# A change to a kernel

A Trainium2 kernel in Tile. Each change is traced through the code before it is run; then its result is given, and at the end why.

## The inputs

The reference program's inputs, by name, type and shape:

~~~text
x: float32 [32, 100, 256]
ctx_1024: float32 [32, 361, 256]
L0_attn_Wq: float32 [256, 256]
L0_attn_Wk: float32 [256, 256]
L0_attn_Wv: float32 [256, 256]
L0_attn_Wo: float32 [256, 256]
L0_xattn_Wq: float32 [256, 256]
L0_xattn_bq: float32 [256]
L0_xattn_Wk: float32 [256, 256]
L0_xattn_bk: float32 [256]
L0_xattn_Wv: float32 [256, 256]
L0_xattn_bv: float32 [256]
L0_xattn_Wo: float32 [256, 256]
L0_xattn_bo: float32 [256]
L0_ffn_norm_gamma: float32 [256]
L0_ffn_slot_norm_gamma: float32 [256]
L0_ffn_slot_embeds: float32 [8, 128, 256]
L0_ffn_w1: float32 [8, 256, 1024]
L0_ffn_b1: float32 [8, 1024]
L0_ffn_w2: float32 [8, 1024, 256]
L0_ffn_b2: float32 [8, 256]
~~~

## The kernel

This version passes the check below. Parts that the changes do not touch are left out, as marked.

~~~python
from contextlib import ExitStack
import concourse.bass as bass
import concourse.tile as tile
from concourse import mybir
from concourse.masks import make_causal_mask, make_identity
from concourse._compat import with_exitstack
F32 = mybir.dt.float32
AF = mybir.ActivationFunctionType
ALU = mybir.AluOpType
# ... lines 10 to 16 stand in the diff
LN_EPS = 1e-5
@with_exitstack
def decoder_layer(ctx: ExitStack, tc: tile.TileContext, a: dict, out: bass.AP):
    nc = tc.nc
    x, cx = a["x"], a["ctx_1024"]
    B, S, D = x.shape
    SK = cx.shape[1]
    NE, NS, _ = a["L0_ffn_slot_embeds"].shape
    HID = a["L0_ffn_w1"].shape[2]
    ND = D // P
    NHC = HID // P
# ... lines 28 to 33 stand in the diff
    HG = 4
    NQ = 4
    KC = [(k, min(P, SK - k)) for k in range(0, SK, P)]
    NKF = SK // P
    def pool(name, bufs, **kw):
        return ctx.enter_context(tc.tile_pool(name=name, bufs=bufs, **kw))
    const = pool("const", 1)
    stat = pool("stat", 4)
# ... lines 42 to 49 stand in the diff
            n *= d
        pe["t"] += COL * passes * n / share
    def matmul(out, lhsT, rhs, share=1, **kw):
        tc.keep_in_program_order(nc.tensor.matmul(out, lhsT=lhsT, rhs=rhs, **kw))
        spend(rhs, 2, share)
# ... lines 55 to 65 stand in the diff
    nc.gpsimd.memset(mhalf, -0.5)
    NB1 = NE * NHC
    NROW = NB1 + 4 * ND
    cols = const.tile([P, NROW], F32, name="cols")
    gg = const.tile([P, ND], F32, name="gg")
    snT = const.tile([P, ND, NE * NS], F32, name="snT")
    BQ, BK, NGM, SGM = NB1, NB1 + ND, NB1 + 2 * ND, NB1 + 3 * ND
    half = const.tile([P, 2], F32, name="half")
# ... lines 74 to 80 stand in the diff
    spad = const.tile([S, NH, 32], F32, name="spad")
    wT = {}
    raws = {}
    def padded(t):
# ... lines 85 to 104 stand in the diff
        raws[nm] = raw
    def turn_raw(nm):
        raw = raws.pop(nm)
        ps = bank(f"ps{nm}")
        pv = ps.rearrange("p (c o) -> p c o", c=ND)
        for oc in range(ND):
            for dc in range(ND):
                transpose(
                    pv[:, dc, oc * P : (oc + 1) * P], raw[:, oc, dc * P : (dc + 1) * P], ident
                )
        w = const.tile([P, ND, D], F32, name=f"wT{nm}")
        nc.vector.tensor_copy(w, pv)
        wT[nm] = w
# ... lines 118 to 127 stand in the diff
            (0, a["L0_ffn_b1"].rearrange("e (c p) -> (e c) p", p=P)),
            (NGM, a["L0_ffn_norm_gamma"].rearrange("(c p) -> c p", p=P)),
            (SGM, a["L0_ffn_slot_norm_gamma"].rearrange("(c p) -> c p", p=P)),
        ):
            nc.scalar.dma_start(out=rows[r0 : r0 + src.shape[0], :], in_=src)
        for nm in ("Wk", "Wq", "Wv", "Wo"):
            w = const.tile([P, ND, D], F32, name=f"xw{nm}")
# ... lines 135 to 140 left out
        se = wpool.tile([P, NE, D], F32, tag="w1", name="se")
# ... lines 142 to 146 left out
        for base, cm, step in ((0, 1, -DK), (DK - 1, -1, DK)):
# ... lines 148 to 159 left out
    def turn_rows(rows):
        ps = bank("ps_cols")
        transpose(ps[:, :NROW], rows, ident[:NROW, :NROW])
        nc.vector.tensor_copy(cols, ps[:, :NROW])
        nc.vector.tensor_tensor(
            gg, cols[:, NGM : NGM + ND], cols[:, SGM : SGM + ND], ALU.mult
        )
# ... lines 167 to 173 stand in the diff
        nc.gpsimd.tensor_tensor(rn, n2, mhalf[:, :NE], ALU.pow)
        for e in range(NE):
# ... lines 176 to 181 stand in the diff
                for e in range(e0, e0 + 4):
                    transpose(
                        ps[:, (e - e0) * NS : (e - e0 + 1) * NS],
                        se[:, e, dc * P : (dc + 1) * P],
                        ident,
                    )
                nc.vector.tensor_scalar(
# ... lines 189 to 298 stand in the diff
            hs = slice(t * HPC, (t + 1) * HPC)
            nc.vector.tensor_tensor(
                p[:, hs, :].rearrange("n (q h) k -> n q h k", q=2),
                sc[:S, 2 * t : 2 * t + 2, : HG * S].rearrange("n q (h k) -> n q h k", h=HG),
                causal.unsqueeze(1).unsqueeze(1).to_broadcast([S, 2, HG, S]),
                ALU.add,
            )
            nc.vector.tensor_reduce(nmax[:, hs], p[:, hs, :], axis=AX.X, op=ALU.max)
# ... lines 307 to 312 left out
        rinv = spool.tile([S, NH], F32, tag="rinv", name="rinv")
        nc.vector.reciprocal(
            rinv.rearrange("n (c q r) -> n q c r", q=NQ, r=2),
            sums.rearrange("n (q c r) -> n q c r", q=NQ, r=2),
        )
        return p, widened(rinv)
    def self_turn(p):
        pTs = []
        for q in range(NQ):
            ps = bank("ps_pT")
            for i in range(HG):
# ... lines 324 to 363 stand in the diff
                transpose(
                    ps[:, k0 : k0 + n], c_sb[:n, i, dc * P : (dc + 1) * P], ident[:n, :n]
# ... lines 366 to 374 stand in the diff
                matmul(
                    ps[:, :SK], lhsT=wT["xWk"][:, dc, oc * P : (oc + 1) * P], rhs=cT[:, dc, :],
                    start=(dc == 0), stop=(dc == ND - 1),
                )
            nc.scalar.activation(
# ... lines 380 to 387 stand in the diff
                matmul(
                    ps[:n, :D], lhsT=cT[:, dc, k0 : k0 + n], rhs=wT["xWv"][:, dc, :],
                    start=(dc == 0), stop=(dc == ND - 1),
# ... lines 391 to 418 stand in the diff
        nc.vector.tensor_reduce(m, sc[:S, :, :SK], axis=AX.X, op=ALU.max, negate=True)
        for q in range(NQ):
            nc.scalar.activation(
                p[:, q, :], sc[:S, q, :SK], AF.Exp, bias=nmax[:, c, q, r : r + 1],
                accum_out=sums[:, c, q, r : r + 1],
            )
        return p
# ... lines 426 to 437 stand in the diff
                nc.vector.tensor_copy(pT[:n], ps[:n, : HG * S])
            pTs.append(pT)
            yield after(0)
        return pTs
    def cross_values(c, halves, rb, oT):
        av = bank("ps_xav")
        for r, pTs in enumerate(halves):
            for ci, (k0, n) in enumerate(KC):
                for q in range(NQ):
                    matmul(
                        av[q * 32 : (q + 1) * 32, :S],
                        lhsT=vpad[:n, ci, c * HPC + 2 * q + r, :],
                        rhs=pTs[ci][:n, q * S : (q + 1) * S],
# ... lines 451 to 574 stand in the diff
        w2 = wpool.tile([P, NHC, D], F32, tag="w2", name="w2")
        nc.sync.dma_start(out=w2, in_=a["L0_ffn_w2"][e].rearrange("(c p) d -> p c d", p=P))
        b2 = wpool.tile([P, D], F32, tag="b2", name="b2", bufs=2)
# ... lines 578 to 607 stand in the diff
        for e in range(NE):
# ... lines 609 to 615 stand in the diff
            nc.vector.tensor_reduce(
                k.mx[:, e, :], ps[:, :nt].rearrange("m (b n) -> m b n", b=nb),
                axis=AX.X, op=ALU.max,
            )
            yield after(0)
# ... lines 621 to 663 stand in the diff
        dT = wk.tile([P, GM, S], F32, tag="dT", name="dT")[:, :nb]
        nc.vector.tensor_tensor(
            dT, lt3, k.mx[:, e, :].unsqueeze(2).to_broadcast([P, nb, S]), ALU.subtract
        )
        cT = wk.tile([P, NTM], F32, tag="cT", name="cT", bufs=3)[:, : k.nt]
        nc.gpsimd.tensor_tensor(cT, k.lt[e], k.nmB, ALU.add)
        nc.scalar.activation(dT, dT, AF.Exp)
# ... lines 671 to 673 left out
        ri = stat.tile([P, GM], F32, tag="ri", name="ri")[:, :nb]
        nc.vector.reciprocal(ri, sm)
        nc.gpsimd.tensor_tensor(dT, dT, ri.unsqueeze(2).to_broadcast([P, nb, S]), ALU.mult)
        yield after(6)
        pd = bank("pd")
        for b in range(nb):
            transpose(pd[:S, b * NS : (b + 1) * NS], dT[:, b, :], ident)
# ... lines 681 to 687 stand in the diff
                matmul(
                    sl[:, b * NS : (b + 1) * NS],
                    lhsT=k.xn[:, b, dc * P : (dc + 1) * P],
                    rhs=disp[:, b * NS : (b + 1) * NS],
                    start=True, stop=True,
                )
            nc.vector.tensor_scalar(
                slT[:, dc, :], sl[:, : nb * NS], cols[:, NGM + dc : NGM + dc + 1], None, ALU.mult
            )
# ... lines 697 to 702 stand in the diff
        n = k.nb * NS
        hT = []
        for hc in range(NHC):
            ph_ = ps_b.tile([P, GM * NS], F32, tag="big", name="ph")
            for dc in range(ND):
                matmul(
                    ph_[:, :n], lhsT=w1[:, dc, hc * P : (hc + 1) * P], rhs=slT[:, dc, :],
                    start=(dc == 0), stop=(dc == ND - 1),
# ... lines 711 to 717 stand in the diff
            hT.append(h)
            between(True)
        for b0 in range(0, k.nb, 2):
            m = min(2, k.nb - b0)
            po = ps_b.tile([P, 2, D], F32, tag="big", name="pe")
            for i in range(m):
                sl = slice((b0 + i) * NS, (b0 + i + 1) * NS)
# ... lines 725 to 734 left out
            def combine(b0=b0, m=m, eo=eo):
# ... lines 736 to 747 left out
                if e == NE - 1:
                    bs = slice(b0, b0 + m)
                    nc.sync.dma_start(
                        out=out[FIRST[g] + b0 : FIRST[g] + b0 + m].rearrange("b n d -> n b d"),
                        in_=xg[g][:, bs],
                    )
# ... lines 754 to 788 stand in the diff
        routing = None
        def clear(exps, first):
            if exps is None or SIZES[g] < GM:
                return True
            if first:
                return left[True] * col <= exps[0]
            return left[False] * 2 * COL * D + 2 >= exps[1] - 2
# ... lines 796 to 821 stand in the diff
_INS = [
    "x", "ctx_1024",
# ... lines 824 to 830 left out
def _rope_table(n):
    import numpy as np
    half = DK // 2
# ... lines 834 to 838 left out
    scale = np.float32(DK**-0.5)
# ... lines 840 to 863 left out
~~~

## The check

Each version is built for the chip and then run in the instruction-level simulator with its race detector on. The run must end, and the outputs must be finite and agree with the reference within bounds. A version can fail by a data race, a semaphore race, a deadlock, NaN or inf, wrong values, a read of memory that it has not written, or a refusal by the build. The simulator fills memory that was never written with NaN and refuses most reads of bytes that still belong to an earlier tile. Tile gives a tile its slot at its first write; tiles of one tag take their slots in the order in which the code first writes them, while other ready work may be reordered; a deadlock over slots is found when the kernel is built.

## Change 1, to the kernel above

~~~diff
--- before.py
+++ after.py
@@ -10,7 +10,7 @@
 AX = mybir.AxisListType
 PSUM = bass.MemoryType.PSUM
 P = 128
-SIZES = (1, 2, 2, 3, 4, 4, 4, 4, 4, 4)
+SIZES = (1, 3, 4, 4, 4, 4, 4, 4, 4)
 NH = 16
 DK = 16
 MASKED = -1e30
@@ -28,6 +28,7 @@
     NG = len(SIZES)
     assert sum(SIZES) == B
     FIRST = [sum(SIZES[:g]) for g in range(NG)]
+    WHERE = [(g, b) for g in range(NG) for b in range(SIZES[g])]
     GM = max(SIZES)
     NTM = GM * S
     HPC = P // DK
@@ -42,8 +43,17 @@
     ps_s = pool("ps_s", 1, space=PSUM)
     ps_m = pool("ps_m", 2, space=PSUM)
     ps_b = pool("ps_b", 2, space=PSUM)
+    xpool = pool("xpool", 3)
+    one = pool("one", 1)
+    two = pool("two", 2)
+    xpTp = pool("xpTp", 9)
+    spool = pool("spool", 2)
+    wpool = pool("expw", 1)
+    ltp = pool("ltp", 9)
+    ep = pool("ep", 2)
+    wk = pool("wk", 2)
     COL = 0.00084
-    pe = {"t": 0.0, "free": [0.0, 0.0]}
+    pe = {"t": 0.0, "free": [0.0, 0.0], "scores": 0.0, "stretch": 1.0}
     def spend(ap, passes, share):
         n = 1
         for d in ap.shape[1:]:
@@ -55,11 +65,40 @@
     def transpose(out, in_, identity):
         tc.keep_in_program_order(nc.tensor.transpose(out, in_, identity))
         spend(identity, 1, 1)
-    def bank(name, drain=2.2):
+    def bank(name, drain=2.4):
         pe["free"] = [pe["free"][1], max(pe["free"][0], pe["t"]) + drain]
         return ps_m.tile([P, 512], F32, tag="mm", name=name)
-    def after(us, exps=None):
-        return pe["t"] + us, exps
+    def after(us, when=None):
+        return pe["t"] + us * pe["stretch"], None, when
+    def scores_after(t, begin, end):
+        return max(t, pe["scores"]), (begin, end), None
+    def score_banks(name, held):
+        pe["scores"] = pe["t"] + held * pe["stretch"]
+        return ps_s.tile([P, NQ, 512], F32, tag="sc", name=name)
+    class Steps:
+        def __init__(self, it):
+            self.it, self.need, self.result = it, (0.0, None, None), None
+        def blocked(self):
+            return self.it is None or (self.need[2] is not None and not self.need[2]())
+        def time(self):
+            t = max(self.need[0], pe["free"][0])
+            return max(t, pe["scores"]) if self.need[1] else t
+        def fits(self):
+            return not self.blocked() and pe["t"] >= self.time()
+        def step(self):
+            try:
+                self.need = next(self.it)
+            except StopIteration as end:
+                self.it, self.result = None, end.value
+    def drive(goal, *others):
+        while goal.it:
+            open_ = [s for s in (goal, *others) if not s.blocked()]
+            ready = [s for s in open_ if s.fits()]
+            if ready:
+                ready[0].step()
+            else:
+                pe["t"] = min(s.time() for s in open_)
+        return goal.result
     ident = const.tile([P, P], F32, name="ident")
     make_identity(nc, ident)
     mhalf = const.tile([P, NE], F32, name="mhalf")
@@ -74,7 +113,7 @@
     qhalf = const.tile([P, 2], F32, name="qhalf")
     bvB = const.tile([P, D], F32, name="bvB")
     boB = const.tile([P, D], F32, name="boB")
-    rope = const.tile([P, 4, S], F32, name="rope")
+    rope = const.tile([P, 2, 2, S], F32, name="rope")
     causal = const.tile([S, S], F32, name="causal")
     ones = const.tile([S, P], F32, name="ones")
     vpad = const.tile([P, len(KC), NH, 32], F32, name="vpad")
@@ -85,20 +124,8 @@
         return t.rearrange("k (m r) (u d) -> k m (r u) d", r=2, d=DK)[:, :, 0::3, :]
     def pairs(t):
         return t.rearrange("k (m r d) -> k m r d", r=2, d=DK)
-    xpool = pool("xpool", 3)
-    tokp = pool("tokp", 3)
-    featp = pool("featp", 2)
-    headp = pool("headp", 1)
-    seqp = pool("seqp", 2)
-    w400 = pool("w400", 10)
-    spool = pool("spool", 2)
-    wpool = pool("expw", 1)
-    ltp = pool("ltp", 9)
-    ep = pool("ep", 2)
-    wk = pool("wk", 2)
-    xg = {}
     def load_raw(nm):
-        raw = wk.tile([P, ND, D], F32, tag="hT", name=f"raw{nm}", bufs=9)
+        raw = wk.tile([P, ND, D], F32, tag="hT", name=f"raw{nm}", bufs=NHC)
         nc.scalar.dma_start(
             out=raw, in_=a[f"L0_attn_{nm}"].rearrange("(c p) d -> p c d", p=P)
         )
@@ -118,10 +145,10 @@
     def load_constants():
         load_raw("Wk")
         load_raw("Wq")
-        nc.scalar.dma_start(out=rope, in_=a["rope"])
+        nc.scalar.dma_start(out=rope, in_=a["rope"].rearrange("p (m f) n -> p m f n", f=2))
         load_raw("Wv")
         load_raw("Wo")
-        rows = w400.tile([P, NTM], F32, tag="w", name="rows")[:NROW, :P]
+        rows = one.tile([P, P], F32, name="rows")[:NROW]
         for r0, src in (
             (BQ, a["L0_xattn_bq"].rearrange("(c p) -> c p", p=P)),
             (BK, a["L0_xattn_bk"].rearrange("(c p) -> c p", p=P)),
@@ -167,7 +194,7 @@
     def slots(se):
         n2 = stat.tile([P, NE], F32, name="n2", bufs=1)
         for e in range(NE):
-            sq = w400.tile([P, NTM], F32, tag="w", name="sq")
+            sq = xpTp.tile([P, HG * S], F32, tag="xpT", name="sq")
             nc.scalar.activation(sq[:, :D], se[:, e, :], AF.Square, accum_out=n2[:, e : e + 1])
         nc.vector.tensor_scalar(n2, n2, 1e-24, None, ALU.max)
         rn = stat.tile([P, NE], F32, name="rn", bufs=1)
@@ -176,6 +203,7 @@
             nc.vector.tensor_scalar(
                 se[:, e, :], se[:, e, :], rn[:, e : e + 1], float(D) ** 0.5, ALU.mult, ALU.mult
             )
+        yield after(10)
         for dc in range(ND):
             for e0 in range(0, NE, 4):
                 ps = bank("ps_sn")
@@ -189,110 +217,118 @@
                     snT[:, dc, e0 * NS : (e0 + 4) * NS], ps, gg[:, dc : dc + 1], None, ALU.mult
                 )
                 yield after(0)
+    xg = {}
     def load_x(g):
-        if g < NG:
+        if g < NG and g not in xg:
             t = xpool.tile([S, GM, D], F32, tag="x", name="x")[:, : SIZES[g]]
             nc.sync.dma_start(
                 out=t, in_=x[FIRST[g] : FIRST[g] + SIZES[g]].rearrange("b n d -> n b d")
             )
             xg[g] = t
-    def layer_stats(src, n, count):
-        st = stat.tile([n, GM, 6], F32, tag="bnst", name="bnst")
-        mv = stat.tile([n, GM, 2], F32, tag="bnmv", name="bnmv")[:, :count]
-        for i in range(count):
-            nc.vector.bn_stats(out=st[:, i, :], in_=src[:, i, :])
-            nc.vector.bn_aggr(out=mv[:, i, :], in_=st[:, i, :])
-        ve = stat.tile([n, GM], F32, tag="ve", name="ve")[:, :count]
-        nc.vector.tensor_scalar(ve, mv[:, :, 1], LN_EPS, None, ALU.add)
-        rstd = stat.tile([n, GM], F32, tag="rstd", name="rstd")[:, :count]
-        nc.gpsimd.tensor_tensor(rstd, ve, mhalf[:n, :count], ALU.pow)
+    def residual(b):
+        g, i = WHERE[b]
+        return xg[g][:, i, :]
+    def layer_stats(src):
+        st = stat.tile([S, 6], F32, tag="bnst", name="bnst")
+        nc.vector.bn_stats(out=st, in_=src)
+        mv = stat.tile([S, 2], F32, tag="bnmv", name="bnmv")
+        nc.vector.bn_aggr(out=mv, in_=st)
+        ve = stat.tile([S, 1], F32, tag="ve", name="ve")
+        nc.vector.tensor_scalar(ve, mv[:, 1:2], LN_EPS, None, ALU.add)
+        rstd = stat.tile([S, 1], F32, tag="rstd", name="rstd")
+        nc.gpsimd.tensor_tensor(rstd, ve, mhalf[:S, :1], ALU.pow)
         return mv, rstd
-    def transposed(xh):
-        nb = xh.shape[1]
-        xhT = featp.tile([P, ND, NTM], F32, tag="xhT", name="xhT")[:, :, : nb * S]
+    def layer_norm(b):
+        mv, rstd = layer_stats(residual(b))
+        xh = two.tile([S, D], F32, tag="xh", name="xh")
+        nc.vector.tensor_scalar(
+            xh, residual(b), mv[:, 0:1], rstd, ALU.subtract, ALU.mult
+        )
+        return xh
+    def transposed(xh, xhT):
+        ps = bank("ps_xhT")
         for dc in range(ND):
-            ps = bank("ps_xhT")
-            for b in range(nb):
-                transpose(
-                    ps[:, b * S : (b + 1) * S], xh[:, b, dc * P : (dc + 1) * P], ident[:S, :S]
-                )
-            nc.scalar.copy(xhT[:, dc, :], ps[:, : nb * S])
-            yield after(0)
+            transpose(
+                ps[:, dc * S : (dc + 1) * S], xh[:, dc * P : (dc + 1) * P], ident[:S, :S]
+            )
+        nc.scalar.copy(xhT, ps[:, : ND * S].rearrange("p (c n) -> p c n", c=ND))
+    def turned(b):
+        xh = layer_norm(b)
+        yield after(4)
+        xhT = two.tile([P, ND, S], F32, tag="xhT", name="xhT", bufs=3)
+        transposed(xh, xhT)
+        yield after(1.5)
         return xhT
-    def layer_norm(src):
-        nb = src.shape[1]
-        mv, rstd = layer_stats(src, S, nb)
-        xh = tokp.tile([S, GM, D], F32, tag="tok", name="xh")[:, :nb]
-        for b in range(nb):
-            nc.vector.tensor_scalar(
-                xh[:, b, :], src[:, b, :], mv[:, b, 0:1], rstd[:, b : b + 1],
-                ALU.subtract, ALU.mult,
-            )
-        return xh
     def widened(rinv):
         heads = rinv.shape[1]
-        wide = spool.tile([S, NH, DK], F32, tag="wide", name="wide")[:, :heads]
+        wide = two.tile([S, NH, DK], F32, tag="wide", name="wide")[:, :heads]
         nc.vector.tensor_copy(wide, rinv.unsqueeze(2).to_broadcast([S, heads, DK]))
         return wide.rearrange("n h d -> n (h d)")
     def spread(wide):
+        n = wide.shape[1] // P
         ps = bank("ps_rb")
-        transpose(ps[:, :S], wide, ident[:S, :S])
-        rb = spool.tile([P, S], F32, tag="rb", name="rb", bufs=3)
-        nc.scalar.copy(rb, ps[:, :S])
+        for c in range(n):
+            transpose(ps[:, c * S : (c + 1) * S], wide[:, c * P : (c + 1) * P], ident[:S, :S])
+        rb = two.tile([P, ND * S], F32, tag="rb", name="rb")[:, : n * S]
+        nc.scalar.copy(rb, ps[:, : n * S])
         return rb
-    def project_out(g, b, oT, w):
+    def project_out(b, oT, w):
         po = bank("ps_o")
         for dc in range(ND):
             matmul(
                 po[:S, :D], lhsT=oT[:, dc, :], rhs=w[:, dc, :],
                 start=(dc == 0), stop=(dc == ND - 1),
             )
-        nc.vector.tensor_tensor(xg[g][:, b, :], po[:S, :D], xg[g][:, b, :], ALU.add)
-    def by_sequence(t):
-        return t.rearrange("p (b n) -> p b n", n=S)
+        nc.vector.tensor_tensor(residual(b), po[:S, :D], residual(b), ALU.add)
     SWAP = [i ^ 1 for i in range(32)]
-    def rotated(nm, xhT, oc):
-        i = 0 if nm == "Wq" else 2
-        nt = xhT.shape[2]
+    def rotation(xhT):
         ps = bank("ps_qk")
-        for dc in range(ND):
-            matmul(
-                ps[:, :nt], lhsT=wT[nm][:, dc, oc * P : (oc + 1) * P], rhs=xhT[:, dc, :],
-                start=(dc == 0), stop=(dc == ND - 1),
-            )
-        t = w400.tile([P, NTM], F32, tag="w", name="ropet")[:, :nt]
-        u = w400.tile([P, NTM], F32, tag="w", name="ropeu")[:, :nt]
-        nc.vector.stream_shuffle(u, ps[:, :nt], SWAP)
-        nc.vector.tensor_tensor(
-            by_sequence(t), by_sequence(ps[:, :nt]),
-            rope[:, i, :].unsqueeze(1).to_broadcast([P, nt // S, S]), ALU.mult,
-        )
-        nc.gpsimd.tensor_tensor(
-            by_sequence(u), by_sequence(u),
-            rope[:, i + 1, :].unsqueeze(1).to_broadcast([P, nt // S, S]), ALU.mult,
-        )
-        return t, u
-    def self_v(b, xhT):
+        for m, nm in enumerate(("Wq", "Wk")):
+            for oc in range(ND):
+                at = (m * ND + oc) * S
+                for dc in range(ND):
+                    matmul(
+                        ps[:, at : at + S],
+                        lhsT=wT[nm][:, dc, oc * P : (oc + 1) * P], rhs=xhT[:, dc, :],
+                        start=(dc == 0), stop=(dc == ND - 1),
+                    )
+        def by(v):
+            return v.rearrange("p (m c n) -> p m c n", m=2, c=ND)
+        def table(f):
+            return rope[:, :, f, :].unsqueeze(2).to_broadcast([P, 2, ND, S])
+        n = 2 * ND * S
+        t = one.tile([P, n], F32, tag="ropet", name="ropet")
+        u = one.tile([P, n], F32, tag="ropeu", name="ropeu")
+        nc.vector.stream_shuffle(u, ps[:, :n], SWAP)
+        nc.vector.tensor_tensor(by(t), by(ps[:, :n]), table(0), ALU.mult)
+        nc.gpsimd.tensor_tensor(by(u), by(u), table(1), ALU.mult)
+        nc.gpsimd.tensor_tensor(t, t, u, ALU.add)
+        kT = one.tile([P, ND, 2, S], F32, tag="rotk", name="rotk")
+        for r in range(2):
+            nc.scalar.activation(
+                kT[:, :, r, :], by(t)[:, 1], AF.Copy, scale=half[:, r : r + 1]
+            )
+        return by(t)[:, 0], kT
+    def self_v(xhT):
         pv = bank("ps_v")
         for dc in range(ND):
             matmul(
-                pv[:S, :D], lhsT=xhT[:, dc, b * S : (b + 1) * S], rhs=wT["Wv"][:, dc, :],
+                pv[:S, :D], lhsT=xhT[:, dc, :], rhs=wT["Wv"][:, dc, :],
                 start=(dc == 0), stop=(dc == ND - 1),
             )
         nc.scalar.copy(padded(spad), pairs(pv[:S, :D]))
-    def self_scores(b, qT, kT):
-        tok = slice(b * S, (b + 1) * S)
-        p = seqp.tile([S, NH * S], F32, tag="p", name="p").rearrange("n (h k) -> n h k", h=NH)
+    def self_scores(qT, kT):
+        p = one.tile([S, NH, S], F32, tag="p", name="p")
         sums = spool.tile([S, NH], F32, tag="sums", name="sums")
         nmax = spool.tile([S, NH], F32, tag="nmax", name="nmax")
-        sc = ps_s.tile([P, NQ, 512], F32, tag="sc", name="sc")
+        sc = score_banks("sc", 4.5)
         for c in range(ND):
             for q in range(NQ):
                 rows_ = slice(q * 32, (q + 1) * 32)
                 matmul(
                     sc[:S, q, c * 2 * S : (c + 1) * 2 * S],
-                    lhsT=qT[rows_, c, tok],
-                    rhs=kT[rows_, c, :, tok],
+                    lhsT=qT[rows_, c, :],
+                    rhs=kT[rows_, c, :, :],
                     share=NQ, start=True, stop=True,
                 )
         for t in range(2):
@@ -324,40 +360,67 @@
                 transpose(
                     ps[:S, i * S : (i + 1) * S], p[:, q * HG + i, :], ident[:S, :S]
                 )
-            pT = w400.tile([P, HG * S], F32, tag="w", name="pT")
-            nc.scalar.copy(pT[:S], ps[:S, : HG * S])
+            pT = two.tile([S, HG * S], F32, tag="pT", name="pT", bufs=NQ)
+            nc.scalar.copy(pT, ps[:S, : HG * S])
             pTs.append(pT)
             yield after(0)
         return pTs
     def self_values(pTs, rb):
-        oT = spool.tile([P, ND, S], F32, tag="oT", name="oT")
+        av = bank("ps_av", 3.0)
         for c in range(ND):
-            av = bank("ps_av", 3.0)
             for r in range(2):
                 for q in range(NQ):
                     matmul(
-                        av[q * 32 : (q + 1) * 32, :S],
+                        av[q * 32 : (q + 1) * 32, c * S : (c + 1) * S],
                         lhsT=spad[:, c * HPC + 2 * q + r, :],
-                        rhs=pTs[q][:S, (2 * c + r) * S : (2 * c + r + 1) * S],
+                        rhs=pTs[q][:, (2 * c + r) * S : (2 * c + r + 1) * S],
                         share=NQ, start=(r == 0), stop=(r == 1),
                     )
-            nc.vector.tensor_tensor(oT[:, c, :], av[:, :S], rb[c], ALU.mult)
+        oT = one.tile([P, ND, S], F32, tag="oT", name="oT")
+        nc.vector.tensor_tensor(oT.rearrange("p c n -> p (c n)"), av[:, : ND * S], rb, ALU.mult)
+        return oT
+    selfed = set()
+    def self_attention(rows):
+        for b in range(B):
+            yield after(0, lambda: b <= state["crossed"] + 2 and WHERE[b][0] in xg)
+            if b == 0:
+                turn_raw("Wk")
+                turn_raw("Wq")
+            xhT = yield from turned(b)
+            qT, kT = rotation(xhT)
+            if b == 0:
+                turn_raw("Wv")
+                turn_rows(rows)
+            rotated = after(7)[0]
             yield after(0)
-        return oT
+            self_v(xhT)
+            yield scores_after(rotated, 4.5, 8.5)
+            p, wide = self_scores(qT, kT)
+            if b == 0:
+                turn_raw("Wo")
+            yield after(9.5)
+            pTs = yield from self_turn(p)
+            yield after(0.5)
+            rb = spread(wide)
+            yield after(1.5)
+            oT = self_values(pTs, rb)
+            yield after(1.8)
+            project_out(b, oT, wT["Wo"])
+            selfed.add(b)
     ctxs = {}
-    def load_ctx(bb):
-        if bb < B and bb not in ctxs:
-            c_sb = seqp.tile([P, len(KC), D], F32, tag="ctx", name="ctx")
+    def load_ctx(b):
+        if b < B and b not in ctxs:
+            c_sb = two.tile([P, len(KC), D], F32, tag="ctx", name="ctx")
             nc.sync.dma_start(
-                out=c_sb[:, :NKF, :], in_=cx[bb, : NKF * P].rearrange("(c p) d -> p c d", p=P)
+                out=c_sb[:, :NKF, :], in_=cx[b, : NKF * P].rearrange("(c p) d -> p c d", p=P)
             )
             if SK > NKF * P:
-                nc.sync.dma_start(out=c_sb[: SK - NKF * P, NKF, :], in_=cx[bb, NKF * P :])
-            ctxs[bb] = c_sb
-    def context_turned(bb):
-        load_ctx(bb)
-        c_sb = ctxs.pop(bb)
-        cT = seqp.tile([P, ND, SK], F32, tag="ctxT", name="ctxT", bufs=1)
+                nc.sync.dma_start(out=c_sb[: SK - NKF * P, NKF, :], in_=cx[b, NKF * P :])
+            ctxs[b] = c_sb
+    def context(b):
+        load_ctx(b)
+        c_sb = ctxs.pop(b)
+        cT = one.tile([P, ND, SK], F32, tag="ctxT", name="ctxT")
         for dc in range(ND):
             ps = bank("ps_cT")
             for i, (k0, n) in enumerate(KC):
@@ -366,9 +429,9 @@
                 )
             nc.scalar.copy(cT[:, dc, :], ps[:, :SK])
             yield after(0)
-        return cT
-    def context_keys(cT):
-        kT = seqp.tile([P, ND, SK], F32, tag="kT", name="kT")
+        load_ctx(b + 1)
+        yield after(1)
+        kT = one.tile([P, ND, SK], F32, tag="kT", name="kT")
         for oc in range(ND):
             ps = bank("ps_kT")
             for dc in range(ND):
@@ -380,8 +443,6 @@
                 kT[:, oc, :], ps[:, :SK], AF.Identity, bias=cols[:, BK + oc : BK + oc + 1]
             )
             yield after(0)
-        return kT
-    def context_values(cT):
         for i, (k0, n) in enumerate(KC):
             ps = bank("ps_xv")
             for dc in range(ND):
@@ -391,28 +452,31 @@
                 )
             nc.vector.tensor_tensor(padded(vpad[:n, i]), pairs(ps[:n, :D]), pairs(bvB[:n]), ALU.add)
             yield after(0)
-    def cross_q(xhT, oc, qT):
-        ps = bank("ps_xq")
-        nt = xhT.shape[2]
-        for dc in range(ND):
-            matmul(
-                ps[:, :nt], lhsT=wT["xWq"][:, dc, oc * P : (oc + 1) * P], rhs=xhT[:, dc, :],
-                start=(dc == 0), stop=(dc == ND - 1),
-            )
-        for r in range(2):
-            nc.vector.tensor_scalar(
-                qT[:, oc, r, :], ps[:, :nt], cols[:, BQ + oc : BQ + oc + 1],
-                qhalf[:, r : r + 1], ALU.add, ALU.mult,
-            )
-    def cross_scores(b, c, r, kT, qT, nmax, sums):
-        p = seqp.tile([S, NH * S], F32, tag="p", name="xp")[:, : NQ * SK].rearrange(
-            "n (q k) -> n q k", q=NQ
-        )
-        sc = ps_s.tile([P, NQ, 512], F32, tag="sc", name="xsc")
+        return kT
+    def cross_q(xhT):
+        qT = one.tile([P, ND, 2, S], F32, tag="xqT", name="xqT")
+        ps = bank("ps_xq", 2.8)
+        for oc in range(ND):
+            for dc in range(ND):
+                matmul(
+                    ps[:, oc * S : (oc + 1) * S],
+                    lhsT=wT["xWq"][:, dc, oc * P : (oc + 1) * P], rhs=xhT[:, dc, :],
+                    start=(dc == 0), stop=(dc == ND - 1),
+                )
+        for oc in range(ND):
+            for r in range(2):
+                nc.vector.tensor_scalar(
+                    qT[:, oc, r, :], ps[:, oc * S : (oc + 1) * S],
+                    cols[:, BQ + oc : BQ + oc + 1], qhalf[:, r : r + 1], ALU.add, ALU.mult,
+                )
+        return qT
+    def cross_scores(c, r, kT, qT, nmax, sums):
+        p = two.tile([S, NQ, SK], F32, tag="xp", name="xp")
+        sc = score_banks("xsc", 6.5)
         for q in range(NQ):
             rows_ = slice(q * 32, (q + 1) * 32)
             matmul(
-                sc[:S, q, :SK], lhsT=qT[rows_, c, r, b * S : (b + 1) * S], rhs=kT[rows_, c, :],
+                sc[:S, q, :SK], lhsT=qT[rows_, c, r, :], rhs=kT[rows_, c, :],
                 share=NQ, start=True, stop=True,
             )
         m = nmax[:, c, :, r]
@@ -426,12 +490,12 @@
     def cross_turn(p):
         pTs = []
         for ci, (k0, n) in enumerate(KC):
-            ps = bank("ps_xpT", 2.6)
+            ps = bank("ps_xpT", 2.8)
             for q in range(NQ):
                 transpose(
                     ps[:n, q * S : (q + 1) * S], p[:, q, k0 : k0 + n], ident[:S, :S]
                 )
-            pT = w400.tile([P, HG * S], F32, tag="w", name="xpT")
+            pT = xpTp.tile([P, HG * S], F32, tag="xpT", name="xpT")
             if ci == 1:
                 nc.scalar.copy(pT[:n], ps[:n, : HG * S])
             else:
@@ -451,124 +515,45 @@
                         share=NQ, start=(r == 0 and ci == 0), stop=(r == 1 and ci == len(KC) - 1),
                     )
         nc.vector.tensor_tensor(oT[:, c, :], av[:, :S], rb, ALU.mult)
-    def attention(g):
-        nb, nt = SIZES[g], SIZES[g] * S
-        xh = layer_norm(xg[g])
-        load_ctx(FIRST[g])
-        if g == 0:
-            turn_raw("Wk")
-            turn_raw("Wq")
-        yield after(2 + 1.5 * nb)
-        xhT = yield from transposed(xh)
-        yield after(1.5)
-        qT = headp.tile([P, ND, NTM], F32, tag="rotq", name="rotq")[:, :, :nt]
-        kT = headp.tile([P, ND, 2, NTM], F32, tag="masked", name="rotk")[:, :, :, :nt]
-        for oc in range(ND):
-            for nm in ("Wk", "Wq"):
-                t, u = rotated(nm, xhT, oc)
-                if nm == "Wq":
-                    nc.gpsimd.tensor_tensor(qT[:, oc, :], t, u, ALU.add)
-                else:
-                    nc.gpsimd.tensor_tensor(t, t, u, ALU.add)
-                    for r in range(2):
-                        nc.scalar.activation(
-                            kT[:, oc, r, :], t, AF.Copy, scale=half[:, r : r + 1]
-                        )
-                yield after(0)
-        rotation = pe["t"] + 2 + 2 * nb
-        if g == 0:
-            turn_raw("Wv")
-            turn_rows(rows)
-        cT = yield from context_turned(FIRST[g])
-        if nb > 1:
-            load_ctx(FIRST[g] + 1)
-        yield after(1.5)
-        keys = {0: (yield from context_keys(cT))}
-        yield from context_values(cT)
-        again = rotation
-        turned = None
-        for s in range(nb + 1):
-            if s < nb:
-                yield max(again, pe["t"]), (4.5, 8.5)
-                p, wide = self_scores(s, qT, kT)
-                again = pe["t"] + 9
-                yield after(0)
-            if g == 0 and s == 0:
-                turn_raw("Wo")
-                yield from slots(se)
-            if s > 0:
-                self_v(s - 1, xhT)
-                yield max(turned[2], pe["t"]), None
-                pTs = yield from self_turn(turned[0])
-                yield after(1)
-                rb = [spread(turned[1][:, c * P : (c + 1) * P]) for c in range(ND)]
-                yield after(1.2)
-                valued = yield from self_values(pTs, rb)
-                yield after(1.8)
-                project_out(g, s - 1, valued, wT["Wo"])
-                yield after(0)
-            if s < nb:
-                turned = p, wide, pe["t"] + 9.5
-        yield after(1.5)
-        xh = layer_norm(xg[g])
-        nc.gpsimd.tensor_tensor(
-            xg[g], xg[g], boB[:S].unsqueeze(1).to_broadcast([S, nb, D]), ALU.add
-        )
-        yield after(2 + 1.5 * nb)
-        xhT = yield from transposed(xh)
-        yield after(1.5)
-        qT = headp.tile([P, ND, 2, NTM], F32, tag="masked", name="xqT")[:, :, :, :nt]
-        for oc in range(ND):
-            cross_q(xhT, oc, qT)
-            yield after(0)
-        quads = [(b, c, r) for b in range(nb) for c in range(ND) for r in range(2)]
-        nmax, sums, oT = {}, {}, {}
-        again = pe["t"] + 2.5
-        scored = first_half = None
+    def cross_attention(b):
+        kT = yield from context(b)
+        yield after(0, lambda: b in selfed)
+        yield after(1.2)
+        xh_steps = turned(b)
+        need = next(xh_steps)
+        nc.gpsimd.tensor_tensor(residual(b), residual(b), boB[:S], ALU.add)
+        yield need
+        xhT = yield from xh_steps
+        qT = cross_q(xhT)
+        again = after(2.2)[0]
+        nmax = spool.tile([S, ND, NQ, 2], F32, tag="xnmax", name="xnmax")
+        sums = spool.tile([S, ND, NQ, 2], F32, tag="xsums", name="xsums")
+        oT = one.tile([P, ND, S], F32, tag="xoT", name="xoT")
+        quads = [(c, r) for c in range(ND) for r in range(2)]
+        halves = []
         for i in range(len(quads) + 1):
             if i < len(quads):
-                b, c, r = quads[i]
-                if (c, r) == (0, 0):
-                    nmax[b] = spool.tile([S, ND, NQ, 2], F32, tag="nmax", name="xnmax")
-                    sums[b] = spool.tile([S, ND, NQ, 2], F32, tag="sums", name="xsums")
-                yield max(again, pe["t"]), (2.3, 5.5)
-                p = cross_scores(b, c, r, keys[b], qT, nmax[b], sums[b])
-                again = pe["t"] + 6.5
-                yield after(0)
+                yield scores_after(again, 2.3, 5.5)
+                p = cross_scores(*quads[i], kT, qT, nmax, sums)
+                again = pe["scores"]
             if i > 0:
-                b, c, r = quads[i - 1]
-                yield max(scored[1], pe["t"]), None
-                pTs = yield from cross_turn(scored[0])
-                if r == 0:
-                    first_half = pTs
-                    if c == 1 and b + 1 < nb:
-                        cT = yield from context_turned(FIRST[g] + b + 1)
-                        if b + 2 < nb:
-                            load_ctx(FIRST[g] + b + 2)
-                        yield after(1.5)
-                        keys[b + 1] = yield from context_keys(cT)
-                else:
-                    rinv = spool.tile([S, HPC], F32, tag="rinv", name="xrinv")
-                    nc.vector.reciprocal(rinv, sums[b][:, c].rearrange("n q r -> n (q r)"))
+                yield max(before[1], pe["t"]), None, None
+                halves.append((yield from cross_turn(before[0])))
+                c, r = quads[i - 1]
+                if r == 1:
+                    rinv = spool.tile([S, HPC], F32, tag="xrinv", name="xrinv")
+                    nc.vector.reciprocal(rinv, sums[:, c].rearrange("n q r -> n (q r)"))
                     wide = widened(rinv)
                     yield after(1)
                     rb = spread(wide)
                     yield after(1.2)
-                    if c == 0:
-                        oT[b] = spool.tile([P, ND, S], F32, tag="oT", name="xoT")
-                    cross_values(c, (first_half, pTs), rb, oT[b])
-                    if c == 1:
-                        done = pe["t"] + 2
-                        if b + 1 < nb:
-                            yield after(0)
-                            yield from context_values(cT)
-                        yield max(done, pe["t"]), None
-                        project_out(g, b, oT.pop(b), wT["xWo"])
-                    yield after(0)
+                    cross_values(c, halves, rb, oT)
+                    halves = []
             if i < len(quads):
-                scored = p, again
-        yield after(1.5)
-        yield from prepare(g)
+                before = p, again
+        yield after(1.8)
+        project_out(b, oT, wT["xWo"])
+        state["crossed"] = b
     def load_expert(e):
         w1 = wpool.tile([P, ND, HID], F32, tag="w1", name="w1")
         nc.sync.dma_start(out=w1, in_=a["L0_ffn_w1"][e].rearrange("(c p) h -> p c h", p=P))
@@ -578,30 +563,38 @@
         nc.sync.dma_start(out=b2, in_=a["L0_ffn_b2"][e].partition_broadcast(P))
         return w1, w2, b2
     class Group:
-        pass
+        def __init__(self, g):
+            self.nb, self.nt = SIZES[g], SIZES[g] * S
+            self.xn = ep.tile([S, GM, D], F32, tag="xn", name="xn")[:, : self.nb]
+            self.xnT = one.tile([P, ND, NTM], F32, tag="xnT", name="xnT")[:, :, : self.nt]
     groups = {}
-    def prepare(g):
-        k = groups[g] = Group()
-        nb, nt = SIZES[g], SIZES[g] * S
-        k.nb, k.nt = nb, nt
-        mv, rstd = layer_stats(xg[g], S, nb)
-        q = stat.tile([S, GM], F32, tag="q", name="q")[:, :nb]
-        nc.vector.tensor_scalar(q, mv[:, :, 1], float(D), None, ALU.mult)
+    def tokens(k, i, b):
+        mv, rstd = layer_stats(residual(b))
+        q = stat.tile([S, 1], F32, tag="q", name="q")
+        nc.vector.tensor_scalar(q, mv[:, 1:2], float(D), None, ALU.mult)
         nc.vector.tensor_tensor(q, q, rstd, ALU.mult)
         nc.vector.tensor_tensor(q, q, rstd, ALU.mult)
         nc.vector.tensor_scalar(q, q, 1e-24, None, ALU.max)
-        r = stat.tile([S, GM], F32, tag="r", name="r")[:, :nb]
-        nc.gpsimd.tensor_tensor(r, q, mhalf[:S, :nb], ALU.pow)
+        r = stat.tile([S, 1], F32, tag="r", name="r")
+        nc.gpsimd.tensor_tensor(r, q, mhalf[:S, :1], ALU.pow)
         nc.vector.tensor_scalar(r, r, float(D) ** 0.5, None, ALU.mult)
         nc.vector.tensor_tensor(r, r, rstd, ALU.mult)
-        k.xn = tokp.tile([S, GM, D], F32, tag="tok", name="xn")[:, :nb]
-        for b in range(nb):
-            nc.vector.tensor_scalar(
-                k.xn[:, b, :], xg[g][:, b, :], mv[:, b, 0:1], r[:, b : b + 1],
-                ALU.subtract, ALU.mult,
-            )
-        yield after(4 + 1.5 * nb)
-        xnT = yield from transposed(k.xn)
+        nc.vector.tensor_scalar(
+            k.xn[:, i, :], residual(b), mv[:, 0:1], r, ALU.subtract, ALU.mult
+        )
+    def prepare(g):
+        k = Group(g)
+        nb, nt = k.nb, k.nt
+        def turn_tokens(i):
+            transposed(k.xn[:, i, :], k.xnT[:, :, i * S : (i + 1) * S])
+        for i in range(nb):
+            yield from cross_attention(FIRST[g] + i)
+            yield after(0)
+            tokens(k, i, FIRST[g] + i)
+            if i > 0:
+                turn_tokens(i - 1)
+        yield after(7, lambda: state["slots"].it is None and state["routed"] >= NE - 1)
+        turn_tokens(nb - 1)
         yield after(1.5)
         k.lt = [ltp.tile([P, NTM], F32, tag="lt", name="lt")[:, :nt] for _ in range(NE)]
         k.mx = ep.tile([P, NE, GM], F32, tag="mx", name="mx")[:, :, :nb]
@@ -609,7 +602,7 @@
             ps = bank("ps_lt")
             for dc in range(ND):
                 matmul(
-                    ps[:, :nt], lhsT=snT[:, dc, e * NS : (e + 1) * NS], rhs=xnT[:, dc, :],
+                    ps[:, :nt], lhsT=snT[:, dc, e * NS : (e + 1) * NS], rhs=k.xnT[:, dc, :],
                     start=(dc == 0), stop=(dc == ND - 1),
                 )
             nc.scalar.copy(k.lt[e], ps[:, :nt])
@@ -621,43 +614,38 @@
         nm = stat.tile([S, GM], F32, tag="cnm", name="cnm")[:, :nb]
         cs = stat.tile([S, GM], F32, tag="cs", name="cs")[:, :nb]
         diag = wk.tile([S, GM, S], F32, tag="diag", name="diag", bufs=1)[:, :nb]
-        again = pe["t"] + 1.5
+        turned_ = after(1.5)[0]
         for b0 in range(0, nb, 2):
             m = min(2, nb - b0)
-            yield max(again, pe["t"]), (2.5, 6)
-            ps = ps_s.tile([P, NQ, 512], F32, tag="sc", name="ps_l").rearrange(
-                "n (b h) s -> n b (h s)", b=2
-            )
+            yield scores_after(turned_, 2.8, 6)
+            ps = score_banks("ps_l", 6.5).rearrange("n (b h) s -> n b (h s)", b=2)
             for i in range(m):
                 for e in range(NE):
                     transpose(
                         ps[:S, i, e * NS : (e + 1) * NS],
                         k.lt[e][:, (b0 + i) * S : (b0 + i + 1) * S], ident,
                     )
-                yield after(0)
             nc.vector.tensor_reduce(
                 nm[:, b0 : b0 + m], ps[:S, :m], axis=AX.X, op=ALU.max, negate=True
             )
             for i in range(m):
                 b = b0 + i
-                ex = wk.tile([S, NE * NS], F32, tag="ex", name="ex", bufs=1)
                 nc.scalar.activation(
-                    ex, ps[:S, i], AF.Exp, bias=nm[:, b : b + 1], accum_out=cs[:, b : b + 1]
+                    ps[:S, i], ps[:S, i], AF.Exp, bias=nm[:, b : b + 1], accum_out=cs[:, b : b + 1]
                 )
                 nc.vector.tensor_scalar(
                     diag[:, b, :], ident[:S, :S], nm[:, b : b + 1], None, ALU.mult
                 )
-            again = pe["t"] + 6
-        yield max(again, pe["t"]), None
+        yield after(3.5)
         k.ci = ep.tile([S, GM], F32, tag="cinv", name="cinv")[:, :nb]
         nc.vector.reciprocal(k.ci, cs)
         ps = bank("ps_nm")
         matmul(
             ps[:, :nt], lhsT=ones, rhs=diag.rearrange("k b n -> k (b n)"), start=True, stop=True
         )
-        k.nmB = ep.tile([P, NTM], F32, tag="nmB", name="nmB")[:, :nt]
+        k.nmB = one.tile([P, NTM], F32, tag="nmB", name="nmB", bufs=2)[:, :nt]
         nc.scalar.copy(k.nmB, ps[:, :nt])
-        yield after(1)
+        groups[g] = k
     def route(k, e):
         nb = k.nb
         lt3 = k.lt[e].rearrange("m (b n) -> m b n", b=nb)
@@ -681,7 +669,7 @@
         disp = wk.tile([S, GM * NS], F32, tag="disp", name="disp", bufs=1)[:, : nb * NS]
         nc.vector.tensor_copy(disp, pd[:S, : nb * NS])
         yield after(2)
-        slT = wk.tile([P, ND, GM * NS], F32, tag="slT", name="slT")[:, :, : nb * NS]
+        slT = wk.tile([P, ND, GM * NS], F32, tag="slT", name="slT", bufs=1)[:, :, : nb * NS]
         for dc in range(ND):
             sl = bank("sl")
             for b in range(nb):
@@ -697,6 +685,7 @@
             if dc + 1 < ND:
                 yield after(0)
         return slT, cT
+    late = []
     def run_expert(g, e, w, slT, cT, between):
         w1, w2, b2 = w
         k = groups[g]
@@ -711,7 +700,7 @@
                 )
                 if dc + 1 < ND:
                     between(True)
-            h = wk.tile([P, GM * NS], F32, tag="hT", name="hT", bufs=9)
+            h = wk.tile([P, GM * NS], F32, tag="hT", name="hT", bufs=NHC)
             nc.scalar.activation(
                 h[:, :n], ph_[:, :n], AF.Gelu, bias=cols[:, e * NHC + hc : e * NHC + hc + 1]
             )
@@ -754,35 +743,24 @@
             while late:
                 late.pop(0)[1]()
             late.append((pe["t"] + 1.5, combine))
-    class Steps:
-        def __init__(self, it):
-            self.it, self.need, self.result = it, (0.0, None), None
-        def step(self):
-            try:
-                self.need = next(self.it)
-            except StopIteration as end:
-                self.it, self.result = None, end.value
-        def finish(self):
-            while self.it:
-                self.step()
-            return self.result
-    def fits(need):
-        return pe["t"] >= max(need, pe["free"][0])
-    late = []
     load_x(0)
     rows, se = load_constants()
     make_constants()
     load_ctx(0)
-    Steps(attention(0)).finish()
     load_x(1)
+    state = {"crossed": -1, "slots": Steps(slots(se)), "routed": NE}
+    own = Steps(self_attention(rows))
+    drive(Steps(prepare(0)), own, state["slots"])
     w = load_expert(0)
-    ready = Steps(route(groups[0], 0)).finish()
+    ready = drive(Steps(route(groups[0], 0)))
     todo = [(g, e) for g in range(NG) for e in range(NE)]
     steps = None
     for i, (g, e) in enumerate(todo):
         if e == 0:
             load_x(g + 2)
-            steps = Steps(attention(g + 1) if g + 1 < NG else iter(()))
+            state["routed"] = 0
+            steps = Steps(prepare(g + 1) if g + 1 < NG else iter(()))
+            pe["stretch"] = 1.2 if SIZES[g] == GM else 1.0
         nxt = todo[i + 1] if i + 1 < len(todo) else None
         col = COL * SIZES[g] * NS * 2
         left = {True: ND * NHC, False: NHC * SIZES[g]}
@@ -796,26 +774,27 @@
         def between(first):
             nonlocal routing
             left[first] -= 1
-            if late and fits(late[0][0]):
+            if late and pe["t"] >= max(late[0][0], pe["free"][0]):
                 late.pop(0)[1]()
             if not first and nxt is not None:
                 if routing is None and left[False] <= NHC * SIZES[g] - 4:
                     if nxt[1] == 0 and steps.it and left[False] <= NHC * SIZES[g] // 2:
-                        steps.finish()
+                        drive(steps, own)
                     if nxt[1] > 0 or not steps.it:
                         routing = Steps(route(groups[nxt[0]], nxt[1]))
                         routing.step()
-                if routing and routing.it and (fits(routing.need[0]) or left[False] < 3):
+                        state["routed"] = nxt[1]
+                elif routing and routing.it and (routing.fits() or left[False] < 3):
                     routing.step()
-            for _ in range(2):
-                if steps.it is None or not fits(steps.need[0]):
-                    break
-                if not clear(steps.need[1], first):
-                    break
-                steps.step()
+            budget = 1 if SIZES[g] == GM else 2
+            for s in (steps, own):
+                while budget and s.fits() and clear(s.need[1], first):
+                    t = pe["t"]
+                    s.step()
+                    budget -= pe["t"] > t
         run_expert(g, e, w, *ready, between)
         if nxt is not None:
-            ready = routing.finish()
+            ready = drive(routing)
             w = load_expert(nxt[1])
     while late:
         late.pop(0)[1]()
~~~

### Trace

1. The hunks in order.
 - SIZES becomes nine groups. WHERE maps a sequence to (group, index).
 - The pools are re-split into `one`, `two` and `xpTp`.
 - `after`, `scores_after`, `score_banks`, `Steps` and `drive` form a new trace-time scheduler over `pe["t"]` and `pe["free"]`.
 - `rope` becomes [P,2,2,S]. `rows` moves to pool `one`. hT bufs go from 9 to NHC.
 - `slots` uses tag xpT and gains yields.
 - LayerNorm, transpose, rotation and values work per sequence, with several results in one PSUM bank.
 - `self_attention` becomes one generator over all B. It now holds `turn_raw` and `turn_rows(rows)`.
 - `context` merges turning, keys and values. `cross_attention` and `prepare` become a second generator.
 - The logit Exp writes in place in PSUM. nmB moves pool. slT gets bufs=1.
 - The main loop drives `prepare`, `own` and `slots` together.

2. Sizes. 1+3+7*4 = 32 equals the old 1+2+2+3+6*4 = 32, so the assert holds. The rearranges and the old pool name w400 are consistent with S=100, D=256, ND=2, NS=128, NE=8. A bank holds 512 fp32: `rotation` uses 2*ND*S = 400, `transposed` and `spread` at most 200. These fit.

3. Several groups per bank. In `rotation` each (m, oc) group runs `start=(dc == 0)` to `stop` before the next begins. The Trainium skill's PSUM page says `first_mm` clears bits and not data, so finished columns survive. In `self_values` each quadrant q sees c=0 r=0, c=0 r=1, c=1 r=0, c=1 r=1: one open group per quadrant at a time. Closed.

4. Operands. Is `activation(ps[:S, i], ps[:S, i], AF.Exp, ...)` legal? ScalarE writes fp32 to PSUM, and the Trainium skill's SBUF page reports measured ScalarE PSUM writes whose second block lands in the next bank. The reduce that read the banks produces `nm`, which is the bias, so the order is a data dependency. `rope` as (m f) maps old index 0,1 to Wq and 2,3 to Wk, matching `enumerate(("Wq", "Wk"))`. Its broadcast has three free dims, like the causal add. Gpsimd touches only t, u and rope, all in SBUF.

5. Slots shared by both generators. xh, wide and rb each hold at most one live tile for `own` and one for the cross generator, against 2 slots. xp: scores p0; p1, turn p0; p2, turn p1; two live against 2. pT: four against 4. slT with one slot: `route` for the next expert steps only when `not first`, after the first-phase matmuls that read the old slT. lt with 9 slots: the logits wait for `state["routed"] >= NE - 1`, set after `routing.step()`, and that first step already traces the reads of lt[7]. No slot cycle found.

6. Blocking in `drive`. The cross side waits for `b in selfed`. `own` waits for `b <= state["crossed"] + 2` and for the group to be in xg. The next sequence needed is crossed+1, which own may run, and load_x(g+2) is issued before prepare(g+1). `open_` is not empty there.

7. Who writes `cols` and `gg`, and when? The printed writer is `turn_rows`: `nc.vector.tensor_copy(cols, ps[:, :NROW])`, followed by gg. The removed `attention(0)` called `turn_rows(rows)` before `context_turned` and `context_keys`, so program text fixed the order. Now the call is in `self_attention` at b == 0, after `xhT = yield from turned(b)` and `rotation(xhT)`, while the reader `bias=cols[:, BK + oc : BK + oc + 1]` is in `context`, in the other generator. Does anything hold the keys back? `cross_attention` runs `kT = yield from context(b)` first, and `yield after(0, lambda: b in selfed)` comes only after it. The yields inside `context` carry no `when`. Only simulated time is left.

8. `drive(Steps(prepare(0)), own, state["slots"])` by hand, with t=0, free=[0,0], and SK = 361 (its exact value barely matters).
 - All three are ready; `ready[0]` is prepare. Context dc=0: free=[0,2.4], t about 0.30. Its need is 0.30 and free[0]=0, so it is ready again.
 - Context dc=1: free=[2.4,2.70], t about 0.61. All are now limited by 2.4; t=2.4.
 - prepare resumes: `load_ctx(b + 1)`, `yield after(1)`, need 3.4.
 - own steps: its first yield, whose `when` is true; then `turn_raw("Wk")` gives free=[2.70,4.8], t about 2.83, and `turn_raw("Wq")` gives free=[4.8,5.23], t about 3.26. `layer_norm`, then `yield after(4)`: need about 7.26.
 - prepare's time is max(3.4, 4.8)=4.8, own's is 7.26, slots' is 4.8. Nothing is ready; t=4.8.
 - prepare is first in the list: it takes bank "ps_kT", two matmuls, then `nc.scalar.activation(kT[:, oc, :], ..., bias=cols[:, BK + oc ...])`.

9. At that trace point own still waits until 7.26, then has `yield after(1.5)` in `turned`, then the rotation, before it reaches `turn_rows`. So the key activation precedes the first write of cols by two own yields. Would another start time or SK reverse this? prepare waits 1 after its turn, own waits 4 and then 1.5, and prepare is first in every tie. The order is robust, and no race on the chip decides it: it is the order of the trace.

10. Can dependency tracking repair the order? Tile derives RAW, WAR and WAW from tile access history. A read traced before the write becomes the first side of a WAR edge, so the copy into cols would be placed after the read. The read thus gets bytes that nothing has written. Lines 135 to 159 are partly left out, but rows with the bias are transposed into cols only in `turn_rows`, and a full copy there would supersede anything earlier.

11. gg has the same hazard in `slots`: after `yield after(10)` it reads `gg[:, dc : dc + 1]` with no `when` on turn_rows. That order depends on time only. The cols read comes earlier.

12. Ranking. The shared slots, bank packing and in-place Exp hold. The certain fault, met first, is the key bias read of `cols` before its first write. Since cols has no slot before its first write, the build may also stop on it as a cycle. The direct description is a read of memory never written, so the forecast is a failure of that kind.

Verdict before the run: it reads memory that it has not written, or goes out of bounds (chance of passing: 5 in 100).

### Result

The version read memory that it had not written, or went out of bounds.

~~~text
RuntimeError: Attempt to read data for sbuf tensor cols_104 (id: 8) accessed memory that's uninitialized
~~~

## Trying a fix

Steps 7 to 9 found it: `cols_104` is `cols`, read as the key bias before `turn_rows(rows)` is traced. Both readers, the keys and step 11's `gg` in `slots`, need a `when` on that call; gating them keeps the schedule, whereas an early call would reorder TensorE.

~~~diff
--- before.py
+++ after.py
@@ -204,5 +204,5 @@
                 se[:, e, :], se[:, e, :], rn[:, e : e + 1], float(D) ** 0.5, ALU.mult, ALU.mult
             )
-        yield after(10)
+        yield after(10, lambda: state["rows"])
         for dc in range(ND):
             for e0 in range(0, NE, 4):
@@ -392,4 +392,5 @@
                 turn_raw("Wv")
                 turn_rows(rows)
+                state["rows"] = True
             rotated = after(7)[0]
             yield after(0)
@@ -431,5 +432,5 @@
             yield after(0)
         load_ctx(b + 1)
-        yield after(1)
+        yield after(1, lambda: state["rows"])
         kT = one.tile([P, ND, SK], F32, tag="kT", name="kT")
         for oc in range(ND):
@@ -749,5 +750,5 @@
     load_ctx(0)
     load_x(1)
-    state = {"crossed": -1, "slots": Steps(slots(se)), "routed": NE}
+    state = {"crossed": -1, "slots": Steps(slots(se)), "routed": NE, "rows": False}
     own = Steps(self_attention(rows))
     drive(Steps(prepare(0)), own, state["slots"])
~~~

The key bias and the slot scale can now be traced only after `cols` and `gg` are written. While both readers are blocked, `own` stays open: sequence 0 is within `crossed + 2`, group 0 is loaded, and no condition stands before `turn_rows(rows)`, so `open_` is never empty. No tile or bank is added. The remaining risk is a second fault hidden by the first, since the first run stopped early. Chance of passing: 85 in 100.

The patched version passed the check.

The run confirms that the two gates leave no read of unwritten bytes; the patched version was not run on a chip. It cures the fault and gives up keys emitted during sequence 0's turn and rotation. So "gating them keeps the schedule" is too strong: the gates also reorder TensorE, since sequence 0's key matmuls now come after its rotation and `turn_rows(rows)`. No run tested the `slots` gate alone. "Both readers" is too few: `cross_q` with `cols[:, BQ + oc : BQ + oc + 1]`, `route` and `run_expert` also read `cols`, all behind `b in selfed` in the trace.

## Why change 1 failed

The rule is Tile's: dependencies come from the access history in program order, so a read traced before the first write has no write to wait for, and the later copy must follow the read. A delay in modelled time is no dependency.

In the earlier passing kernel, `attention(0)` called `turn_rows(rows)` before `context_turned` and `context_keys`. On a chip (not run) the failing order would be the same, so sequence 0's keys would get whatever bytes SBUF held as bias.

The trace in hindsight. Steps 7 to 9 decided it; their times 2.4, 4.8 and 7.26 recount correctly with SK = 361.

Step 1 is false in "The main loop drives `prepare`, `own` and `slots` together": `slots` is driven only by the call before the loop, and the loop drives `steps` and `own`. Step 1's "gains yields" is also off: `slots` gains one, `yield after(10)`.

Step 2's S=100 and NE=8 are printed, in the input shapes. Step 10 rested partly on left-out lines; the message confirms that nothing in them had written the bytes read. It also settles step 12's doubt: no slot cycle stopped the build.

Step 11's `gg` read was ordered only by modelled time, and the message does not show it going wrong. The patched version gives it an explicit condition, so a change of the delays can no longer put it first.

To carry over. When straight-line code is split into generators interleaved by modelled time, check for each tile that one generator writes and another reads that an explicit condition, and not just a delay, puts the write first in the emitted order.
